# A change to a kernel

A Trainium2 kernel in raw Bass. Each change is traced through the code before it is run; then its result is given, and at the end why.

## The inputs

From the reference program:

~~~python
kernel_name = 'mk_xattn_ffn_d2_seqx_r4_fa2ed1'
~~~

The reference program's inputs, by name, type and shape:

~~~text
x: float32 [4, 1024, 256]
ctx_768: float32 [4, 77, 192]
mask_BxS2_bk0: bool [4, 77]
mask_BxS2_bf1: bool [4, 77]
L0_xattn_ln_x_g: float32 [192]
L0_xattn_ln_x_b: float32 [192]
L0_xattn_ln_l_g: float32 [256]
L0_xattn_ln_l_b: float32 [256]
L0_xattn_qn_g: float32 [64]
L0_xattn_kn_g: float32 [64]
L0_xattn_Wq: float32 [256, 256]
L0_xattn_Wkv: float32 [512, 192]
L0_xattn_Wlkv: float32 [512, 256]
L0_xattn_Wo: float32 [256, 256]
L0_xattn_bo: float32 [256]
L0_ffn_router_w: float32 [8, 256]
L0_ffn_w1: float32 [8, 1024, 256]
L0_ffn_b1: float32 [8, 1024]
L0_ffn_w2: float32 [8, 256, 1024]
L0_ffn_b2: float32 [8, 256]
L1_xattn_Wq: float32 [256, 256]
L1_xattn_Wk: float32 [192, 256]
L1_xattn_Wv: float32 [192, 256]
L1_xattn_Wo: float32 [256, 256]
L1_ffn_gate_w: float32 [256, 8]
L1_ffn_w1: float32 [8, 256, 512]
L1_ffn_w2: float32 [8, 256, 512]
L1_ffn_w3: float32 [8, 512, 256]
~~~

## The kernel

This version passes the check below. Parts that the changes do not touch are left out, as marked.

~~~python
from contextlib import ExitStack
import concourse.bass as bass
from concourse import mybir
F32 = mybir.dt.float32
F16 = mybir.dt.float16
I32 = mybir.dt.int32
U32 = mybir.dt.uint32
U8 = mybir.dt.uint8
ALU = mybir.AluOpType
ACT = mybir.ActivationFunctionType
AX = mybir.AxisListType
P = 128
B = 4
S = 1024
T = B * S // P
TB = S // P
D = 256
# ... lines 18 to 23 left out
H0, HD0 = 4, 64
# ... lines 25 to 29 left out
WS = 64.0
# ... lines 31 to 35 left out
    def sb(self, name, shape, dt=F32):
        return self.stack.enter_context(self.nc.sbuf_tensor(name, shape, dt))
    def ps(self, name, shape, dt=F32):
        return self.stack.enter_context(self.nc.psum_tensor(name, shape, dt))
    def sem(self, name):
        handle = self.nc.alloc_semaphore(name=name)
        self.own.append(handle)
        return handle
# ... lines 44 to 49 left out
def setup(nc, mem, g):
# ... lines 51 to 58 left out
    g.gain = mem.sb("gain", [P, HD0])
# ... lines 60 to 73 left out
def attention0_inputs(nc, g, a):
    with ExitStack() as st:
# ... lines 76 to 79 left out
        mv = m.sb("mv_c", [M, B, 2])
        ve = m.sb("ve_c", [M, B])
        rstd = m.sb("rstd_c", [M, B])
# ... lines 83 to 88 stand in the diff
        rn = m.sb("rn_c", [M, B * H0])
        kn = m.sb("kn_c", [M, B * H0, HD0])
        khl = m.sb("khl_c", [M, 2, B * H0, HD0], F16)
        mask = m.sb("mask_c", [M, B], U8)
        gq = m.sb("gq_row", [P, HD0])
        gk = m.sb("gk_row", [P, HD0])
# ... lines 95 to 106 left out
        v_step, p_step = m.sem("c_v_step"), m.sem("c_p_step")
        t_done, ev, kv_done, sq_done = m.sem("c_t_done"), m.sem("c_ev"), m.sem("c_kv"), m.sem("c_sq")
        x_step, ld_next = m.sem("c_x"), m.sem("ld_next")
# ... lines 110 to 115 stand in the diff
        def _(sp):
            sp.dma_start(ctx[:], a["ctx"].rearrange("b m d -> m b d")).then_inc(ld_ctx, 16)
            sp.wait_ge(ld_w, 32)
# ... lines 119 to 126 stand in the diff
            sp.wait_ge(ld_next, 16 * 5)
            for arrived in g.x_in:
                sp.wait_ge(arrived, 16)
        @block.scalar
        def _(act):
# ... lines 132 to 145 left out
            act.copy(g.ctxT[:, 0, :, 0:M], tr[:, 0, 0:B * M].rearrange("p (b m) -> p b m", b=B)).then_inc(ev, 1)
            act.copy(g.ctxT[0:DC - P, 1, :, 0:M],
# ... lines 148 to 150 left out
            act.activation(lnT[:, 0], tr[:, 2, 0:B * M].rearrange("p (b m) -> p b m", b=B), ACT.Identity,
                           bias=bx[:, 0:1], scale=gx[:, 0:1]).then_inc(ev, 1)
            act.activation(lnT[0:DC - P, 1], tr[0:DC - P, 3, 0:B * M].rearrange("p (b m) -> p b m", b=B),
                           ACT.Identity, bias=bx[0:DC - P, 1:2], scale=gx[0:DC - P, 1:2]).then_inc(ev, 1)
# ... lines 155 to 160 stand in the diff
                own_v = tr[0:M, b // 2, b % 2 * D:b % 2 * D + D].rearrange("p (h o d) -> p h o d", o=2, d=HD1)
                for o in range(2):
                    act.copy(g.v1[:, b, o:H1:2, o * HD1:(o + 1) * HD1], own_v[:, :, o, :]).then_inc(v1_ev, 1)
            act.wait_ge(v_step, 16)
            act.copy(khl[:, 0], kn[:]).then_inc(hi_done, 1)
            act.wait_ge(kt_done, 1)
            t16 = tr[:].bitcast(F16)
            for n in range(2):
                act.copy(g.kctx[:, n, :, 0:M],
# ... lines 170 to 172 left out
        def _(pool):
# ... lines 174 to 192 left out
            pool.tensor_tensor(rn[:], ss[:], g.neghalf[0:M, 0:B * H0], ALU.pow).then_inc(p_step, 1)
# ... lines 194 to 197 left out
        def _(dve):
# ... lines 199 to 209 left out
            dve.tensor_scalar(ve[:], mv[:, :, 1], LN_EPS, None, ALU.add).then_inc(v_step, 1)
            dve.wait_ge(p_step, 3)
            for b in range(B):
                dve.tensor_scalar(zc[:, b, :], ctx[:, b, :], mv[:, b, 0:1], rstd[:, b:b + 1],
                                  ALU.subtract, ALU.mult).then_inc(v_step, 1)
# ... lines 215 to 217 left out
            dve.tensor_reduce(odd[:], own[:].rearrange("p (r o) -> p o r", o=2), AX.X, ALU.add).then_inc(k1_step, 1)
            dve.wait_ge(k1_step, 2)
            dve.tensor_scalar(g.bias1[:], mask1[:], 1.0, -MASKED, ALU.subtract, ALU.mult).then_inc(k1_step, 1)
            for b in range(B - 1):
                token_rows(b)
            dve.wait_ge(sq_done, 1)
            dve.tensor_reduce(ss[:], sq[:].rearrange("p b (h d) -> p (b h) d", d=HD0), AX.X,
                              ALU.add).then_inc(v_step, 1)
            dve.wait_ge(v_step, 14)
            dve.tensor_scalar(ss[:], ss[:], 1.0 / HD0, RMS_EPS ** 2, ALU.mult, ALU.max).then_inc(v_step, 1)
# ... lines 228 to 233 stand in the diff
                              kv[:, :, 0:D].rearrange("p b (h d) -> p b h d", d=HD0),
                              rn[:].rearrange("p (b h o) -> p b h o", b=B, o=1).to_broadcast([M, B, H0, HD0]),
# ... lines 236 to 241 left out
            dve.tensor_scalar(g.shift[:, B:B + 1], gabs[:], -float(HD0), None, ALU.mult).then_inc(v_step, 1)
            dve.tensor_scalar(g.shift[0:M, 0:B], mask[:], 1.0, -MASKED, ALU.subtract, ALU.mult).then_inc(v_step, 1)
            dve.wait_ge(v_step, 20)
            dve.tensor_scalar(g.shift[0:M, 0:B], g.shift[0:M, 0:B], g.shift[0:M, B:B + 1], None,
                              ALU.add).then_inc(v_step, 1)
            dve.wait_ge(hi_done, 1)
            dve.tensor_tensor(khl[:, 1], kn[:], khl[:, 0], ALU.subtract).then_inc(v_step, 1)
# ... lines 249 to 253 left out
            for b in range(B):
                for hg in range(2):
                    dve.tensor_tensor(g.k1[:, b, hg], kT1[:, hg, b:b + 1, :].to_broadcast([P, 2, M]),
                                      odd[:].rearrange("p (o n) -> p o n", n=1).to_broadcast([P, 2, M]),
# ... lines 258 to 263 stand in the diff
                for _ in range(n):
                    pe.matmul(kv[:, 0, :], g.ident16[:, 0:M], g.blank[:].bitcast(F16).rearrange("p c d -> p (c d)")[:, 0:2 * D],
# ... lines 266 to 283 left out
            for b in range(B):
                pe.matmul(kv[:, b, :], lnT[:, 0, b, :], wkv[:, 0, :], start=True, stop=False)
                last = pe.matmul(kv[:, b, :], lnT[0:DC - P, 1, b, :], wkv[0:DC - P, 1, :], start=False, stop=True)
# ... lines 287 to 307 left out
def summarise(dve, g, run, t0, t1, twice):
# ... lines 309 to 311 left out
    dve.tensor_tensor(tmp[:, 0, :], stats[:, :, 1], stats[:, :, 4], ALU.add).then_inc(steps, 1)
    dve.tensor_tensor(tmp[:, 1, :], stats[:, :, 1], stats[:, :, 4], ALU.subtract).then_inc(steps, 1)
    dve.tensor_tensor(tmp[:, 2, :], stats[:, :, 2], stats[:, :, 5], ALU.add).then_inc(steps, 1)
# ... lines 315 to 318 left out
    dve.scalar_tensor_tensor(tmp[:, 0, :], tmp[:, 3, :], D / 4, tmp[:, 2, :], ALU.mult, ALU.add).then_inc(steps, 1)
    dve.wait_ge(steps, seen + 6)
    grow, eps = (1.0 + LN_EPS, LN_EPS ** 2) if twice else (1.0, LN_EPS)
    dve.tensor_scalar(ve, tmp[:, 0, :], grow / D, eps, ALU.mult, ALU.add).then_inc(steps, 1)
# ... lines 323 to 325 left out
def attention0(nc, g, a):
    HALF = S // 2
    KT = TB + 1
    UNITS = 4
    STEPS = UNITS * KT
# ... lines 331 to 335 left out
    pieces_at = {(b, j): 2 + len(BESIDE) * b + i for b in range(B - 1) for i, j in enumerate(BESIDE)}
    pieces_at.update({(B - 1, j): TB * B - 3 + i for i, j in enumerate((5, 9, 13))})
    ROWS_AFTER = 4
    with ExitStack() as st:
# ... lines 340 to 345 stand in the diff
        rn = m.sb("rn0", [P, 2, 2 * H0])
        qk = m.sb("qk0", [P, 2, 2 * H0, HD0])
        hl = m.sb("hl0", [P, 2, 2, 2 * H0, HD0], F16)
        turned = m.sb("turned", [P, 2, 2, 2, 2, KEYS], F16)
        v = m.sb("v0", [P, 2, KT, D])
        pr = m.sb("probs", [P, 4, 2, HALF])
# ... lines 352 to 357 stand in the diff
        split = m.sb("w_split0", [P, 2, 2, PIECE], F16)
        lo = m.ps("lower_banks", [P, 4, 512])
# ... lines 360 to 363 left out
        t3 = [hi[:].bitcast(F16)[:, i, :].rearrange("p (h t) -> p h t", t=P) for i in range(2)]
        zT_turn = hi[:, 0, 0:2 * P].rearrange("p (k t) -> p k t", k=2)
        pden = hi[:, 1, :]
        py = hi[:, 1, :].rearrange("p (c d) -> p c d", c=2)
# ... lines 368 to 370 left out
        def qk_bank(t):
            return lo[:, 1 + t % 3, :] if t < TB else mid[:, 1, :]
        def v_bank(t):
            return mid[:, t % 2, 0:D] if t < TB else hi[:, 1, 0:D]
        def parts_bank(t):
            return t3[t % 2] if t < TB else t3[0]
        def y_bank(x):
            return spare_py if x == UNITS * B - 1 else py
        def queries(b, part, pair):
            return turned[:, b % 2, 0, part, pair, :]
        def keys(b, part, pair):
            return turned[:, b % 2, 1, part, pair, :]
        z_done, t1_done, e1_done, mm_done = m.sem("l_z"), m.sem("l_t1"), m.sem("l_e1"), m.sem("l_mm")
        sq_done, v_ev, ss_done, rn_done, qk_done = m.sem("l_sq"), m.sem("l_v"), m.sem("l_ss"), m.sem("l_rn"), m.sem("l_qk")
        hi_done, lo_done, t3_done, e3_done = m.sem("l_hi"), m.sem("l_lo"), m.sem("l_t3"), m.sem("l_e3")
        n_done, bo_done, vc_done = m.sem("l_n"), m.sem("l_bo"), m.sem("l_vc")
# ... lines 387 to 392 stand in the diff
        second_kept = m.sem("a_second")
        recycle(nc, g, m)
# ... lines 395 to 398 left out
        def pipeline(stages):
            for s in range(-1, TB + LAG):
                for stage, lag, start in stages:
                    if start <= s - lag < TB:
                        stage(s - lag)
        def turned_at(b, j):
            return b < B - 1 and j % 2 == 0 and j // 2 < TB
        def projected_at(b, j):
            return b < B - 1 and j % 2 == 1 and 0 < j < 2 * TB
        def parted_at(b, j):
            return b < B - 1 and j % 2 == 1 and 0 <= (j - 3) // 2 < TB
        DEN_AT = {0: -1, 6: 0, 10: 1, 16: 2}
        OUT_AT = {2: -2, 4: -1, 12: 0, 14: 1}
        def den_of(b, j):
            u = UNITS * b + DEN_AT[j] if j in DEN_AT else -1
            return u if u >= 0 else None
        def out_of(b, j):
            x = UNITS * b + OUT_AT[j] if j in OUT_AT else -1
            return x if x >= 0 else None
        def units_before(b, j):
            return UNITS * b - 1 + sum(at < j for at in DEN_AT)
# ... lines 420 to 422 left out
        def _(sp):
# ... lines 424 to 441 left out
            def x_rows(b):
                sp.wait_ge(x_done, UNITS * (b + 1))
# ... lines 444 to 464 left out
        def _(pe):
            def turn_z(t):
                pe.wait_ge(z_done, t + 1)
                if 1 <= t < TB:
                    pe.wait_ge(e1_done, t)
                if t >= TB:
                    pe.wait_ge(e3_done, t if t % TB == 0 else t - 1)
                for k in range(2):
# ... lines 473 to 479 stand in the diff
                if 2 <= t < TB:
                    pe.wait_ge(v_ev, t - 1)
                if t >= TB:
# ... lines 483 to 492 stand in the diff
                pe.wait_ge(lo_done, t + 1)
                if 2 <= t < TB:
                    pe.wait_ge(e3_done, t - 1)
                if t >= TB:
                    pe.wait_ge(e1_done, t + 1 if t % TB == TB - 1 else t + 2)
                for what in range(2):
                    for part in range(2):
                        for pair in range(2):
                            h = what * H0 + 2 * pair
                            last = pe.transpose(parts_bank(t)[:, 4 * what + 2 * part + pair, :],
                                                hl[:, t % 2, part, h:h + 2, :].rearrange("p o d -> p (o d)"), g.ident16[:])
                last.then_inc(t3_done, 1)
            def scores(n):
                b, s = divmod(n, STEPS)
                u, k = divmod(s, KT)
                half, pair = divmod(u, 2)
                if n >= 2:
                    pe.wait_ge(e_done, n - 1)
                else:
                    pe.wait_ge(e1_done, TB)
                    pe.wait_ge(qk_done, TB - 1 + n)
# ... lines 514 to 517 left out
                for product, (kp, qp) in enumerate(((0, 0), (0, 1), (1, 0))):
                    for j in range(2):
                        dims = slice(j * HD0, (j + 1) * HD0)
                        last = pe.matmul(sc[0:rows(k), n % 2, j, :], keys(b, kp, pair)[dims, k * P:k * P + rows(k)],
                                         queries(b, qp, pair)[dims, half * HALF:(half + 1) * HALF],
                                         start=(product == 0), stop=(product == 2))
                last.then_inc(s_done, 1)
            def values(n):
                b, s = divmod(n, STEPS)
                u, k = divmod(s, KT)
                pair = u % 2
                pe.wait_ge(e_done, n + 1)
                if n == 0:
                    pe.wait_ge(v_ev, TB)
                if k == 0 and n > 0:
                    pe.wait_ge(ou_done, UNITS * b + u)
                for j in range(2):
                    h = 2 * pair + j
                    last = pe.matmul(po[j * HD0:(j + 1) * HD0, :], v[0:rows(k), b % 2, k, h * HD0:(h + 1) * HD0],
                                     pr[0:rows(k), n % 4, j, :], start=(k == 0), stop=(k == KT - 1))
                last.then_inc(pv_done, 1)
            def denominators(u, tile, added):
                pe.wait_ge(acc_done, TB * (u + 1))
                pe.wait_ge(v_ev, tile)
                if u > 0:
                    pe.wait_ge(r_done, u)
                if added > 0:
                    pe.wait_ge(x_done, added)
                for j in range(2):
                    last = pe.matmul(pden[j * HD0:(j + 1) * HD0, :], g.ones[:, 0:HD0], acc[:, u % 2, j, :],
# ... lines 548 to 554 stand in the diff
                    pe.wait_ge(x_done, x)
# ... lines 556 to 563 stand in the diff
                if turned_at(b, j):
                    turn_z(tile)
                if den_of(b, j) is not None:
                    denominators(den_of(b, j), tile, outputs_before(b, j))
                if out_of(b, j) is not None:
                    output(out_of(b, j), tile, units_before(b, j))
                if projected_at(b, j):
                    if units_before(b, j) > 0:
                        pe.wait_ge(r_done, units_before(b, j))
                    if outputs_before(b, j) > 0:
                        pe.wait_ge(x_done, outputs_before(b, j))
                    project(tile)
                if parted_at(b, j):
                    turn_parts(TB * (b + 1) + (j - 3) // 2)
            turn_z(0)
            turn_z(1)
            project(0)
            project(1)
            pipeline([(turn_z, 0, 2), (project, 1, 2), (turn_parts, 4, 0),
                      (lambda l: l >= TB - 2 and scores(l - TB + 2), 3, 0)])
            for b in range(B):
                for j in range(SLOTS):
                    n = STEPS * b + 2 * j
                    if n:
                        scores(n + 1)
                    if n + 2 < STEPS * B:
                        scores(n + 2)
                    values(n)
                    between(b, j)
                    values(n + 1)
            denominators(UNITS * B - 1, TB * B, UNITS * B - 2)
            output(UNITS * B - 2, TB * B, UNITS * B)
            output(UNITS * B - 1, TB * B, UNITS * B)
            pe.wait_ge(x_done, UNITS * B)
        @block.scalar
        def _(act):
# ... lines 600 to 616 stand in the diff
                    act.wait_ge(t3_done, t - 1)
                act.copy(hl[:, t % 2, 0], qk[:, t % 2]).then_inc(hi_done, 1)
            def parts_out(t):
                act.wait_ge(t3_done, t + 1)
                at = t % TB * P
                act.copy(turned[:, t // TB % 2, :, :, :, at:at + P].rearrange("p w f n t -> p (w f n) t"), parts_bank(t)
                         ).then_inc(e3_done, 1)
            def weight_high(q):
                act.wait_ge(w_ld[q % 2], 16 * (q // 2) + 16)
                act.wait_ge(w_kept[q % 2], 16 * (q // 2) + 16)
                act.mul(split[:, q % 2, 0, :], raw[:, q % 2, :], WS).then_inc(w_hi, 1)
# ... lines 628 to 640 left out
            def product_out(u):
                act.wait_ge(pv_done, KT * (u + 1))
                if u >= 2:
                    act.wait_ge(o_done, u - 1)
                act.copy(raw_o[:, u % 2, :], po).then_inc(ou_done, 1)
            def inverse(u):
                act.wait_ge(den_done, u + 1)
                if u >= 2:
                    act.wait_ge(o_done, u - 1)
# ... lines 650 to 655 stand in the diff
            squares(1)
            pipeline([(high, 3, 0), (gain_and_shift, 0, 2), (squares, 1, 2), (parts_out, 4, 0),
                      (lambda l: l in pieces_head and weight_high(pieces_head[l]), 1, 0),
                      (lambda l: l >= TB - 2 and exponentials(l - TB + 2), 4, 0)])
            for b in range(B):
                for j in range(SLOTS):
                    n = STEPS * b + 2 * j
                    tile = TB * (b + 1) + j // 2
                    if n:
                        exponentials(n + 1)
                    if parted_at(b, j):
                        high(TB * (b + 1) + (j - 3) // 2)
                    if n + 2 < STEPS * B:
                        exponentials(n + 2)
                    if (2 * j + 1) % KT == 0:
                        product_out(UNITS * b + (2 * j + 1) // KT - 1)
                    if turned_at(b, j):
                        gain_and_shift(tile)
                    if den_of(b, j) is not None:
                        inverse(den_of(b, j))
                    if projected_at(b, j):
# ... lines 677 to 687 stand in the diff
                pool.wait_ge(ss_done, 2 * t + 2)
                pool.tensor_tensor(rn[:, i, :], ss[:, i, :], g.neghalf[:, 0:2 * H0], ALU.pow).then_inc(rn_done, 1)
                pool.wait_ge(z_done, t + 1)
                pool.tensor_tensor(g.x[:, t, :], g.x[:, t, :], bo[:], ALU.add).then_inc(bo_done, 1)
            for b in range(B):
                pool.wait_ge(mm_done, b * TB + 1)
# ... lines 694 to 700 left out
        def _(dve):
            def center(t):
                if t >= 2:
                    dve.wait_ge(t1_done, t - 1)
                dve.tensor_scalar(z[:, t % 2, :], g.x[:, t, :], g.mean[:, t:t + 1], g.rstd[:, t:t + 1],
                                  ALU.subtract, ALU.mult).then_inc(z_done, 1)
            def sums(t):
                i = t % 2
                dve.wait_ge(sq_done, t + 1)
                dve.tensor_reduce(ss[:, i, :], sq[:, i, :].rearrange("p (h d) -> p h d", d=HD0), AX.X,
                                  ALU.add).then_inc(ss_done, 1)
                dve.wait_ge(ss_done, 2 * t + 1)
                dve.tensor_scalar(ss[:, i, :], ss[:, i, :], 1.0 / HD0, RMS_EPS ** 2, ALU.mult, ALU.max).then_inc(ss_done, 1)
            def norm(t):
                i = t % 2
# ... lines 716 to 728 stand in the diff
                dve.tensor_tensor(hl[:, i, 1], qk[:, i], hl[:, i, 0], ALU.subtract).then_inc(lo_done, 1)
            def sum_up(n):
# ... lines 731 to 734 left out
                if k == 1:
                    if U >= 2:
                        dve.wait_ge(den_done, U - 1)
                    dve.tensor_tensor(acc[:, U % 2], pr[:, (n - 1) % 4], pr[:, n % 4], ALU.add).then_inc(acc_done, 1)
                else:
                    dve.wait_ge(acc_done, TB * U + k - 1)
                    r = rows(k)
                    dve.tensor_tensor(acc[0:r, U % 2], acc[0:r, U % 2], pr[0:r, n % 4], ALU.add).then_inc(acc_done, 1)
# ... lines 743 to 758 stand in the diff
            def weight_low(q):
                dve.wait_ge(w_hi, q + 1)
                dve.scalar_tensor_tensor(split[:, q % 2, 1, :], raw[:, q % 2, :], WS, split[:, q % 2, 0, :],
# ... lines 762 to 768 stand in the diff
            for b in range(B):
# ... lines 770 to 775 stand in the diff
                        center(tile + 1)
                    if parted_at(b, j):
                        low(TB * (b + 1) + (j - 3) // 2)
                    if projected_at(b, j - 1):
# ... lines 780 to 787 stand in the diff
                        sums(tile)
                    if (b, j) in pieces_at:
                        weight_low(pieces_at[b, j])
                    if (b, j) == (B - 1, 6):
                        dve.wait_ge(st_done, LAST)
# ... lines 793 to 799 stand in the diff
def hold(eng, g, sem, value):
    eng.wait_ge(sem, value)
# ... lines 802 to 820 left out
def route(nc, g, layer):
# ... lines 822 to 825 left out
    with ExitStack() as st:
# ... lines 827 to 838 left out
        after, ecol, odd_col = m.sb(nm("after"), [P, NT, E]), m.sb(nm("ecol"), [P, NT]), m.sb(nm("odd_col"), [P, NT])
# ... lines 840 to 931 left out
        def _(act):
            def copy_out(t):
# ... lines 934 to 936 left out
                act.copy(zTs[:, t % 2], pz[t % 2][:, 0:2, :]).then_inc(ev, 1)
            def token_high(t):
                if t % TB == 0:
                    act.wait_ge(g.x_home, 16 * (B * layer + t // TB + 1))
                act.copy(parts[:, t, 0:D], z[:, t % R, :]).then_inc(hi_done, 1)
# ... lines 942 to 954 left out
            for n in range(0, SETS, 2):
# ... lines 956 to 965 left out
                act.activation(lane_hot[0][:], apart[:], ACT.Relu, bias=g.ones[:, 0:1], scale=-1.0).then_inc(lane_act, 1)
# ... lines 967 to 971 left out
        def _(dve):
            def center(t):
                if t >= R:
                    dve.wait_ge(t_done, t - R + 1)
                dve.tensor_scalar(z[:, t % R, :], g.x[:, t, :], g.mean[:, t:t + 1], g.rstd[:, t:t + 1],
                                  ALU.subtract, ALU.mult).then_inc(z_done, 1)
# ... lines 978 to 986 left out
            def choose(b):
# ... lines 988 to 999 left out
                dve.tensor_tensor(wk[:, ts, :], oh0[:, ts, :], oh1[:, ts, :], ALU.add).then_inc(chosen, 1)
                if b == B - 1:
                    dve.wait_ge(chosen, B)
                    for e in range(E):
                        dve.tensor_tensor_scan(passed[:, 1:T + 1, e], g.ones[:, 0:T], wk[:, :, e], 0.0,
                                               ALU.mult, ALU.add).then_inc(scanned, 1)
                step(dve.tensor_tensor(l2[:, ts, :], lg[:, ts, :], over_e(m0[:, ts], TB), ALU.subtract))
                dve.tensor_tensor(sm[:, ts], m1[:, ts], m0[:, ts], ALU.subtract).then_inc(shifted, 1)
# ... lines 1008 to 1102 left out
def experts(nc, g, a, layer):
# ... lines 1104 to 1127 left out
    with ExitStack() as st:
# ... lines 1129 to 1142 left out
        py = [m.ps(nm(f"pyt{i}"), [P, 2, D]) for i in range(C)]
# ... lines 1144 to 1306 left out
        def _(act):
            def weight_high(j):
                act.wait_ge(w_ld[j % 2], 16 * (j // 2 + 1))
                act.wait_ge(w_kept[j % 2], 16 * (j // 2 + 1))
                act.mul(split[:, j % 2, 0, :], raw[:, j % 2, :], WS).then_inc(w_hi, 1)
# ... lines 1312 to 1323 left out
            def high(i, q):
                n = len(units(i)) // cols[i] * blocks[i] + q
                act.wait_ge(g_done if layer else act_done, n + 1)
                if q == 0 and finished(i):
                    act.wait_ge(dn_done, finished(i))
                act.copy(hh[:, i % 2, per[i] * q:per[i] * q + per[i], 0:cols[i] * P],
                         parted(hidden(gt if layer else h32, n), i)).then_inc(hi_done, 1)
# ... lines 1331 to 1342 left out
        def _(dve):
            def weight_low(j):
                dve.wait_ge(w_hi, j + 1)
                dve.scalar_tensor_tensor(split[:, j % 2, 1, :], raw[:, j % 2, :], WS, split[:, j % 2, 0, :],
                                         ALU.mult, ALU.subtract).then_inc(w_lo, 1)
# ... lines 1348 to 1360 left out
            def low(i, q):
                n = len(units(i)) // cols[i] * blocks[i] + q
                if q == 0 and finished(i):
                    dve.wait_ge(dn_done, finished(i))
                dve.wait_ge(hi_done, n + 1)
                own = (slice(None), i % 2, slice(per[i] * q, per[i] * q + per[i]), slice(0, cols[i] * P))
                dve.tensor_tensor(hl[own], parted(hidden(gt if layer else h32, n), i), hh[own], ALU.subtract
                                  ).then_inc(lo_done, 1)
            def result(i):
# ... lines 1370 to 1375 left out
                for c in range(cols[i]):
# ... lines 1377 to 1379 left out
                    if layer == 0:
                        dve.scalar_tensor_tensor(ysb[:, i % 2, c:c + 1, :], y[:, 0:1, :], 1.0 / WS,
                                                 b2[:, bass.ds(e, 1), :], ALU.mult, ALU.add).then_inc(ybias, 1)
# ... lines 1383 to 1407 left out
def attention1(nc, g, a, at):
# ... lines 1409 to 1413 left out
    with ExitStack() as st:
# ... lines 1415 to 1423 left out
        oT = m.sb("oT1", [P, 2, P])
# ... lines 1425 to 1435 left out
        s_done, add_done, max_done, sub_done, e_done = (m.sem("b_" + n) for n in ("s", "add", "max", "sub", "e"))
        sum_done, r_done, n_done = (m.sem("b_" + n) for n in ("sum", "r", "n"))
        pt_done, pt_ev, v_done, o_done, o_ev, y_done, x_done, st_done = (
# ... lines 1439 to 1455 left out
        def _(sp):
# ... lines 1457 to 1465 left out
            for b in range(B):
                sp.wait_ge(x_done, TB * (b + 1))
# ... lines 1468 to 1471 left out
        def _(pe):
# ... lines 1473 to 1476 left out
            def body(base, b0, c, live):
# ... lines 1478 to 1505 left out
                if live(d):
# ... lines 1507 to 1509 left out
                    if d > 0:
                        pe.wait_ge(x_done, t)
# ... lines 1512 to 1518 left out
                    last.then_inc(o_done, 1)
# ... lines 1520 to 1533 left out
                if live(d):
# ... lines 1535 to 1539 left out
                    last.then_inc(y_done, 1)
            steps(pe, body)
        @block.scalar
        def _(act):
# ... lines 1544 to 1547 left out
            act.dma_start(at.wo[:], a["Wo1"].rearrange("(k p) n -> p k n", p=P)).then_inc(ld_o, 16)
            def body(base, b0, c, live):
# ... lines 1550 to 1556 left out
                if live(c):
                    t = base + c
                    act.wait_ge(t_done, t + 1)
                    act.copy(zT[:], front[:, 0:2, :]).then_inc(zT_ev, 1)
                d = c - LAG
                if live(d):
                    t = base + d
                    for n in range(4):
                        act.wait_ge(pt_done, 4 * t + n + 1)
                        act.copy(pT[:, d % 2, 4 * n:4 * n + 4, :], pt[:, n % 2]).then_inc(pt_ev, 1)
                if live(c):
                    t = base + c
                    act.wait_ge(q_done, t + 1)
                    act.copy(qT[:], front[:, 2:4, :]).then_inc(q_ev, 1)
                if live(d):
                    act.wait_ge(o_done, base + d + 1)
                    act.copy(oT[:].rearrange("p n t -> p (n t)"), back[:, 0:2 * P]).then_inc(o_ev, 1)
# ... lines 1574 to 1586 left out
        def _(pool):
            def body(base, b0, c, live):
# ... lines 1589 to 1599 left out
                if live(c - 1):
                    i = (c - 1) % SLOT
                    pool.wait_ge(max_done, base + c)
                    pool.tensor_tensor(s[:, i], s[:, i], per_key(mx[:, i, :]), ALU.subtract).then_inc(sub_done, 1)
            steps(pool, body)
        @block.vector
        def _(dve):
            def center(base, c):
# ... lines 1608 to 1612 left out
                dve.tensor_scalar(z[:, c % 2:c % 2 + 1, :], g.x[:, bass.ds(t, 1), :], mv[:, i, 0:1],
                                  rstd[:, i:i + 1], ALU.subtract, ALU.mult).then_inc(z_done, 1)
# ... lines 1615 to 1617 left out
            def with_eps(base, c):
                t, i = base + c, c % R
                dve.wait_ge(agg_done, t + 1)
                dve.tensor_scalar(ve[:, i:i + 1], mv[:, i, 1:2], LN_EPS, None, ALU.add).then_inc(ve_done, 1)
# ... lines 1622 to 1626 left out
            def body(base, b0, c, live):
# ... lines 1628 to 1630 left out
                if live(c - 1):
# ... lines 1632 to 1637 left out
                    dve.tensor_tensor(s[:, i].rearrange("p (n j) m -> p n j m", n=C),
                                      psc[:, :, 0:4 * M].rearrange("p n (j m) -> p n j m", m=M),
                                      at.bias[:, bass.ds(b0 + (c - 1) // TB, 1), :].rearrange("p (n o) m -> p n o m", n=1)
                                      .to_broadcast([P, C, 4, M]), ALU.add).then_inc(add_done, 1)
                d = c - LAG - 1
                if live(d):
                    t = base + d
                    dve.wait_ge(y_done, t + 1)
                    xt = g.x[:, bass.ds(t, 1), :]
                    dve.tensor_tensor(xt, xt, back[:, 0:D].rearrange("p (o d) -> p o d", o=1), ALU.add).then_inc(x_done, 1)
                    dve.wait_ge(x_done, t + 1)
                    dve.bn_stats(g.stats[:, bass.ds(t, 1), :], xt).then_inc(st_done, 1)
                if live(c - 3):
                    i, t = (c - 3) % SLOT, base + c - 3
                    dve.wait_ge(e_done, t + 1)
                    dve.tensor_reduce(sm[:, i, :], s[:, i], AX.X, ALU.add).then_inc(sum_done, 1)
# ... lines 1654 to 1695 left out
def program(nc, a, out):
# ... lines 1697 to 1700 left out
    g.zrows = nc.dram_tensor("token_parts", [B * S + SPARE, 2 * D], F16, kind="Internal").ap()
    g.rows = [nc.dram_tensor("token_rows", [B * S + SPARE, D], F32, kind="Internal").ap(), out]
    g.spare = [r[B * S:B * S + SPARE, :] for r in g.rows]
    g.parts = [nc.dram_tensor(f"weight_parts{i}", [P, 2, E, n], F16, kind="Internal").ap()
               for i, n in enumerate((4 * PIECE, 3 * PIECE))]
# ... lines 1706 to 1712 left out
    with ExitStack() as whole:
        mem = Mem(nc, whole)
        setup(nc, mem, g)
        with ExitStack() as st:
# ... lines 1717 to 1719 left out
            g.v1 = m.sb("v1_made", [M, B, H1, 32])
            g.bias1 = m.sb("bias1_made", [P, B, M])
# ... lines 1722 to 1732 stand in the diff
        def block_of(w, part, e, offset, n):
            return w[:, part, bass.ds(e, 1), offset:offset + n].rearrange("p o n -> p (o n)")
        with ExitStack() as st:
            wB = Mem(nc, st).sb("weights_b", [P, 2, E, (F0 // P) * D], F16)
# ... lines 1737 to 1742 left out
        with ExitStack() as st:
# ... lines 1744 to 1749 left out
            at.wo = m.sb("wo1", [P, 2, D])
            attention1(nc, g, a, at)
        g.phase = "e1_"
        with ExitStack() as st:
            w3 = Mem(nc, st).sb("weights_3", [P, 2, E, (F1 // P) * D], F16)
# ... lines 1755 to 1770 left out
~~~

## The check

Each version is built for the chip and then run in the instruction-level simulator with its race detector on. The run must end, and the outputs must be finite and agree with the reference within bounds. A version can fail by a data race, a semaphore race, a deadlock, NaN or inf, wrong values, a read of memory that it has not written, or a refusal by the build. The simulator fills memory that was never written with NaN and refuses most reads of bytes that still belong to an earlier tile.

## Change 1, to the kernel above

~~~diff
--- before.py
+++ after.py
@@ -83,6 +83,8 @@
         lnT = m.sb("lnT_c", [P, 2, B, M])
         gx = m.sb("gx", [P, 2])
         bx = m.sb("bx", [P, 2])
+        wqkv = m.sb("wqkv", [P, 2, 3 * D])
+        wo0 = m.sb("wo0", [P, 2, D])
         wkv = m.sb("wkv", [P, 2, 2 * D])
         sq = m.sb("sq_c", [M, B, D])
         ss = m.sb("ss_c", [M, B * H0])
@@ -110,6 +112,7 @@
         hi_done, kt_done, kt_ev = m.sem("c_hi"), m.sem("c_ktd"), m.sem("c_ktev")
         ld_second, made, v1_mm, k1_mm = m.sem("k_ld"), m.sem("k_made"), m.sem("k_vmm"), m.sem("k_kmm")
         v1_ev, k1_step, k1_done = m.sem("k_vev"), m.sem("k_step"), m.sem("k_bd")
+        w_high, w_low = m.sem("c_w_high"), m.sem("c_w_low")
         recycle(nc, g, m)
         block = st.enter_context(nc.Block())
         @block.sync
@@ -119,8 +122,8 @@
             for i in range(B):
                 sp.dma_start(g.x[:, i * TB:(i + 1) * TB, :],
                              a["x"][i * S:(i + 1) * S, :].rearrange("(t p) d -> p t d", p=P)).then_inc(g.x_in[i], 16)
-            sp.dma_start(g.wqkv[:], a["WqkvT"].rearrange("(k p) n -> p k n", p=P)).then_inc(ld_next, 16)
-            sp.dma_start(g.wo[:], a["WoT"].rearrange("(k p) n -> p k n", p=P)).then_inc(ld_next, 16)
+            sp.dma_start(wqkv[:], a["WqkvT"].rearrange("(k p) n -> p k n", p=P)).then_inc(ld_next, 16)
+            sp.dma_start(wo0[:], a["WoT"].rearrange("(k p) n -> p k n", p=P)).then_inc(ld_next, 16)
             sp.dma_start(g.gl[:], a["ln_l_g"].rearrange("(k p) -> p k", p=P), allow_slow_non_contiguous=True).then_inc(ld_next, 16)
             sp.dma_start(g.bl[:], a["ln_l_b"].rearrange("(k p) -> p k", p=P), allow_slow_non_contiguous=True).then_inc(ld_next, 16)
             sp.dma_start(g.bo[:], a["bo"].partition_broadcast(P)).then_inc(ld_next, 16)
@@ -155,6 +158,9 @@
             act.wait_ge(kv_done, 1)
             act.activation(sq[:], kv[:, :, 0:D], ACT.Square).then_inc(sq_done, 1)
             act.copy(g.vctx[:], kv[:, :, D:2 * D]).then_inc(sq_done, 1)
+            act.wait_ge(ld_next, 16 * 5)
+            act.mul(g.wqkv[:, 0], wqkv[:], WS).then_inc(w_high, 1)
+            act.mul(g.wo[:, 0], wo0[:], WS).then_inc(w_high, 1)
             act.wait_ge(v1_mm, 1)
             act.wait_ge(made, 1)
             for b in range(B):
@@ -228,6 +234,9 @@
             token_rows(B - 1)
             dve.wait_ge(x_step, T)
             summarise(dve, g, 1, 0, T, True)
+            dve.wait_ge(w_high, 2)
+            dve.scalar_tensor_tensor(g.wqkv[:, 1], wqkv[:], WS, g.wqkv[:, 0], ALU.mult, ALU.subtract).then_inc(w_low, 1)
+            dve.scalar_tensor_tensor(g.wo[:, 1], wo0[:], WS, g.wo[:, 0], ALU.mult, ALU.subtract).then_inc(w_low, 1)
             dve.wait_ge(p_step, 4)
             dve.wait_ge(sq_done, 2)
             dve.tensor_tensor(kn[:].rearrange("p (b h) d -> p b h d", b=B),
@@ -258,6 +267,7 @@
                                       ALU.mult).then_inc(k1_done, 1)
             dve.wait_ge(k1_done, 2 * B)
             dve.wait_ge(v_step, 22)
+            dve.wait_ge(w_low, 2)
         @block.tensor
         def _(pe):
             def keep_going(n):
@@ -340,6 +350,7 @@
         m = Mem(nc, st)
         z = m.sb("z0", [P, 2, D])
         lnT = m.sb("lnT0", [P, 2, 2, P])
+        ln16 = m.sb("ln_parts", [P, 2, 2, 2, P], F16)
         w, gl, bl, bo, wo = g.wqkv, g.gl, g.bl, g.bo, g.wo
         sq = m.sb("sq0", [P, 2, 2 * D])
         ss = m.sb("ss0", [P, 2, 2 * H0])
@@ -352,6 +363,7 @@
         acc = m.sb("acc", [P, 2, 2, HALF])
         raw_o = m.sb("raw_o", [P, 2, HALF])
         oT = m.sb("oT0", [P, 2, HALF])
+        o16 = m.sb("o_parts", [P, 2, 2, HALF], F16)
         rden = m.sb("rden", [P, 2, HALF])
         cshift = m.sb("cshift", [M, B])
         raw = m.sb("w_raw0", [P, 2, PIECE])
@@ -387,6 +399,7 @@
         s_done, e_done, pv_done = m.sem("a_s"), m.sem("a_e"), m.sem("a_pv")
         acc_done, den_done, r_done, inv_done = m.sem("a_acc"), m.sem("a_den"), m.sem("a_r"), m.sem("a_inv")
         ou_done = m.sem("a_ou")
+        ln_hi, ln_lo, o_hi, o_lo = m.sem("l_lnhi"), m.sem("l_lnlo"), m.sem("a_ohi"), m.sem("a_olo")
         o_done, y_done, x_done, st_done = m.sem("a_o"), m.sem("a_y"), m.sem("a_x"), m.sem("a_st")
         w_ld, w_kept = ([m.sem(f"a_{n}{i}") for i in range(2)] for n in ("w_ld", "w_kept"))
         w_hi, w_lo = m.sem("a_w_hi"), m.sem("a_w_lo")
@@ -473,7 +486,8 @@
                     last = pe.transpose(zT_of(t)[:, k, :], z[:, t % 2, k * P:(k + 1) * P], g.ident[:])
                 last.then_inc(t1_done, 1)
             def project(t):
-                pe.wait_ge(e1_done, t + 1)
+                pe.wait_ge(ln_hi, t + 1)
+                pe.wait_ge(ln_lo, t + 1)
                 if 3 <= t < TB:
                     pe.wait_ge(qk_done, t - 2)
                     pe.wait_ge(sq_done, t - 2)
@@ -483,10 +497,11 @@
                     pe.wait_ge(qk_done, t)
                     pe.wait_ge(sq_done, t)
                     pe.wait_ge(v_ev, t)
-                for k in range(2):
-                    pe.matmul(qk_bank(t), lnT[:, t % 2, k, :], w[:, k, 0:2 * D], start=(k == 0), stop=(k == 1))
-                for k in range(2):
-                    last = pe.matmul(v_bank(t), lnT[:, t % 2, k, :], w[:, k, 2 * D:], start=(k == 0), stop=(k == 1))
+                for bank, columns in ((qk_bank(t), slice(0, 2 * D)), (v_bank(t), slice(2 * D, 3 * D))):
+                    for k in range(2):
+                        for product, (lp, wp) in enumerate(((0, 0), (0, 1), (1, 0))):
+                            last = pe.matmul(bank, ln16[:, t % 2, lp, k, :], w[:, wp, k, columns],
+                                             start=(k == 0 and product == 0), stop=(k == 1 and product == 2))
                 last.then_inc(mm_done, 1)
             def turn_parts(t):
                 pe.wait_ge(hi_done, t + 1)
@@ -548,7 +563,8 @@
                                      start=True, stop=True)
                 last.then_inc(den_done, 1)
             def output(x, tile, inverted):
-                pe.wait_ge(o_done, 2 * (x // 2) + 2)
+                pe.wait_ge(o_hi, 2 * (x // 2) + 2)
+                pe.wait_ge(o_lo, 2 * (x // 2) + 2)
                 pe.wait_ge(v_ev, tile)
                 pe.wait_ge(r_done, inverted)
                 if 0 < x < UNITS * B - 1:
@@ -556,8 +572,9 @@
                 for c in range(2):
                     tok = (2 * (x % 2) + c) * P
                     for pair in range(2):
-                        last = pe.matmul(y_bank(x)[:, c, :], oT[:, pair, tok:tok + P], wo[:, pair, :],
-                                         start=(pair == 0), stop=(pair == 1))
+                        for product, (op, wp) in enumerate(((0, 0), (0, 1), (1, 0))):
+                            last = pe.matmul(y_bank(x)[:, c, :], o16[:, op, pair, tok:tok + P], wo[:, wp, pair, :],
+                                             start=(pair == 0 and product == 0), stop=(pair == 1 and product == 2))
                 last.then_inc(y_done, 1)
             def between(b, j):
                 tile = min(TB * (b + 1) + j // 2, TB * B)
@@ -600,17 +617,21 @@
             def gain_and_shift(t):
                 act.wait_ge(t1_done, t + 1)
                 if t >= 2:
-                    act.wait_ge(mm_done, t - 1)
+                    act.wait_ge(ln_lo, t - 1)
                 for k in range(2):
                     last = act.activation(lnT[:, t % 2, k, :], zT_of(t)[:, k, :], ACT.Identity, bias=bl[:, k:k + 1],
                                           scale=gl[:, k:k + 1])
                 last.then_inc(e1_done, 1)
+                act.wait_ge(e1_done, t + 1)
+                if t >= 2:
+                    act.wait_ge(mm_done, t - 1)
+                act.copy(ln16[:, t % 2, 0], lnT[:, t % 2]).then_inc(ln_hi, 1)
             def squares(t):
                 act.wait_ge(mm_done, t + 1)
                 if t >= 2:
                     act.wait_ge(ss_done, 2 * t - 2)
-                act.activation(sq[:, t % 2, :], qk_bank(t), ACT.Square).then_inc(sq_done, 1)
-                act.copy(v[:, t // TB % 2, t % TB, :], v_bank(t)).then_inc(v_ev, 1)
+                act.activation(sq[:, t % 2, :], qk_bank(t), ACT.Square, scale=1.0 / WS).then_inc(sq_done, 1)
+                act.mul(v[:, t // TB % 2, t % TB, :], v_bank(t), 1.0 / WS).then_inc(v_ev, 1)
             def high(t):
                 act.wait_ge(n_done, t + 1)
                 if t >= 2:
@@ -650,6 +671,11 @@
                 act.activation(rden[:, u % 2, :], pden, ACT.Ln).then_inc(r_done, 1)
                 act.wait_ge(r_done, u + 1)
                 act.activation(rden[:, u % 2, :], rden[:, u % 2, :], ACT.Exp, scale=-1.0).then_inc(inv_done, 1)
+            def output_high(u):
+                act.wait_ge(o_done, u + 1)
+                if u >= 2:
+                    act.wait_ge(y_done, 2 * (u // 2))
+                act.copy(o16[:, 0, u % 2], oT[:, u % 2]).then_inc(o_hi, 1)
             gain_and_shift(0)
             gain_and_shift(1)
             squares(0)
@@ -677,11 +703,14 @@
                         squares(tile)
                     if (b, j) in pieces_at:
                         weight_high(pieces_at[b, j])
+                    if den_of(b, j - 1) is not None:
+                        output_high(den_of(b, j - 1))
                     if parted_at(b, j):
                         parts_out(TB * (b + 1) + (j - 3) // 2)
                     if (2 * j + 2) % KT == 0:
                         product_out(UNITS * b + (2 * j + 2) // KT - 1)
             inverse(UNITS * B - 1)
+            output_high(UNITS * B - 1)
         @block.gpsimd
         def _(pool):
             def root(t, i):
@@ -716,13 +745,16 @@
                 dve.wait_ge(rn_done, t + 1)
                 if t >= 2:
                     dve.wait_ge(hi_done, t - 1)
-                dve.tensor_tensor(qk[:, i], qk_bank(t).rearrange("p (h d) -> p h d", d=HD0),
-                                  rn[:, i, :].rearrange("p (h o) -> p h o", o=1).to_broadcast([P, 2 * H0, HD0]),
-                                  ALU.mult).then_inc(qk_done, 1)
+                dve.scalar_tensor_tensor(qk[:, i], qk_bank(t).rearrange("p (h d) -> p h d", d=HD0), 1.0 / WS,
+                                         rn[:, i, :].rearrange("p (h o) -> p h o", o=1).to_broadcast([P, 2 * H0, HD0]),
+                                         ALU.mult, ALU.mult).then_inc(qk_done, 1)
                 dve.wait_ge(qk_done, t + 1)
                 dve.tensor_tensor(qk[:, i, 0:H0, :], qk[:, i, 0:H0, :],
                                   g.gain[:].rearrange("p (o d) -> p o d", o=1).to_broadcast([P, H0, HD0]),
                                   ALU.mult).then_inc(n_done, 1)
+            def ln_low(t):
+                dve.wait_ge(ln_hi, t + 1)
+                dve.tensor_tensor(ln16[:, t % 2, 1], lnT[:, t % 2], ln16[:, t % 2, 0], ALU.subtract).then_inc(ln_lo, 1)
             def low(t):
                 i = t % 2
                 dve.wait_ge(hi_done, t + 1)
@@ -743,16 +775,17 @@
             def normalise(u):
                 dve.wait_ge(inv_done, u + 1)
                 dve.wait_ge(ou_done, u + 1)
-                if u % 2 == 0 and u > 0:
-                    dve.wait_ge(y_done, u)
                 dve.tensor_tensor(oT[:, u % 2, :], raw_o[:, u % 2, :], rden[:, u % 2, :], ALU.mult).then_inc(o_done, 1)
+            def output_low(u):
+                dve.wait_ge(o_hi, u + 1)
+                dve.tensor_tensor(o16[:, 1, u % 2], oT[:, u % 2], o16[:, 0, u % 2], ALU.subtract).then_inc(o_lo, 1)
             def residual(x):
                 b, i = divmod(x, UNITS)
                 dve.wait_ge(bo_done, TB * b + TB)
                 dve.wait_ge(y_done, x + 1)
                 t = b * TB + 2 * i
                 xt = g.x[:, t:t + 2, :]
-                dve.tensor_tensor(xt, xt, y_bank(x), ALU.add).then_inc(x_done, 1)
+                dve.scalar_tensor_tensor(xt, y_bank(x), 1.0 / WS, xt, ALU.mult, ALU.add).then_inc(x_done, 1)
                 dve.wait_ge(x_done, x + 1)
                 for c in range(2):
                     dve.bn_stats(g.stats[:, t + c, :], g.x[:, t + c, :]).then_inc(st_done, 1)
@@ -762,7 +795,9 @@
                                          ALU.mult, ALU.subtract).then_inc(w_lo, 1)
             center(0)
             center(1)
-            pipeline([(center, -1, 2), (low, 3, 0), (norm, 2, 0), (sums, 1, 0),
+            ln_low(0)
+            ln_low(1)
+            pipeline([(center, -1, 2), (low, 3, 0), (norm, 2, 0), (ln_low, 0, 2), (sums, 1, 0),
                       (lambda l: l in pieces_head and weight_low(pieces_head[l]), 1, 0)])
             center(TB)
             sum_up(1)
@@ -770,6 +805,10 @@
                 for j in range(SLOTS):
                     n = STEPS * b + 2 * j
                     tile = TB * (b + 1) + j // 2
+                    if den_of(b, j - 1) is not None:
+                        normalise(den_of(b, j - 1))
+                    if den_of(b, j - 2) is not None:
+                        output_low(den_of(b, j - 2))
                     if n:
                         sum_up(n + 1)
                     if projected_at(b, j) and tile + 1 < TB * (b + 2):
@@ -780,8 +819,8 @@
                         norm(tile - 1)
                     if n + 2 < STEPS * B:
                         sum_up(n + 2)
-                    if den_of(b, j - 1) is not None:
-                        normalise(den_of(b, j - 1))
+                    if turned_at(b, j):
+                        ln_low(tile)
                     if out_of(b, j) is not None:
                         residual(out_of(b, j))
                     if projected_at(b, j):
@@ -793,7 +832,9 @@
                         summarise(dve, g, 2, 0, LAST, False)
                 if b < B - 2:
                     center(TB * (b + 2))
+            output_low(UNITS * B - 2)
             normalise(UNITS * B - 1)
+            output_low(UNITS * B - 1)
             residual(UNITS * B - 2)
             residual(UNITS * B - 1)
             dve.wait_ge(st_done, T)
@@ -1722,11 +1763,11 @@
             g.kctx = m.sb("kctx", [P, 2, 2 * B, MP], F16)
             g.vctx = m.sb("vctx", [M, B, D])
             g.blank = m.sb("blank", [P, C, D])
-            g.wqkv = m.sb("wqkv", [P, 2, 3 * D])
+            g.wqkv = m.sb("wqkv_parts", [P, 2, 2, 3 * D], F16)
             g.gl = m.sb("gl", [P, 2])
             g.bl = m.sb("bl", [P, 2])
             g.bo = m.sb("bo_row", [P, D])
-            g.wo = m.sb("wo0", [P, 2, D])
+            g.wo = m.sb("wo_parts", [P, 2, 2, D], F16)
             attention0_inputs(nc, g, a)
             attention0(nc, g, a)
         wA = mem.sb("weights_a", [P, 2, E, 2 * F0], F16)
~~~

### Trace

1. Hunks in order.
- Inputs stage: F32 `wqkv` (6144 B per partition) and `wo0` (2048 B) become local; semaphores `w_high`, `w_low`.
- SP loads go to the local buffers under `ld_next`.
- ACT writes `g.wqkv[:, 0]`, `g.wo[:, 0]`. DVE writes `[:, 1]` of each. The closing DVE wait adds `w_low` 2.
- `attention0`: `ln16` (2048 B), `o16` (4096 B); semaphores `ln_hi`, `ln_lo`, `o_hi`, `o_lo`.
- PE: `project` and `output` use three F16 products each, with new waits.
- ACT: `gain_and_shift` adds a copy; `squares` is rescaled; `output_high(u)` is new, called at `den_of(b, j - 1)` and after the loop.
- DVE: `norm` and `residual` are rescaled; `ln_low` and `output_low` are new; `normalise` moves to the top of the slot and loses its `y_done` wait; `output_low` is called at `den_of(b, j - 2)`, and for the last two units after the loop.
- `program`: `g.wqkv`, `g.wo` become F16 `[P, 2, 2, …]`, the same bytes as before.

2. Do the weight parts exist before they are read? ACT runs `act.wait_ge(ld_next, 16 * 5)`, the full count of the five DMAs that use it, so both local buffers have landed. DVE waits `w_high` 2 before subtracting, and SP does not depend on ACT here beyond the `ld_w` 32 that it waits for before its loads. `dve.wait_ge(w_low, 2)` ends the DVE part of the block before `attention0` reads the weights. Shapes agree: `g.wqkv[:, 0]` is `[P, 2, 768]`, `g.wo[:, 0]` is `[P, 2, 256]`. This part holds.

3. Are the new operands legal? The matmuls pair F16 with F16 into F32 PSUM. `start` is set only at k 0, product 0 and `stop` only at k 1, product 2, so each bank keeps one accumulation group. In `norm` and `residual` just one tensor comes from PSUM, within the skill's PSUM page rule of at most one tensor input from there for VectorE. The WS factor is divided out in `squares`, `v`, `qk` and `residual`. The space total cannot be formed from printed lines; growth in `attention0` is 6 KiB.

4. Does the head pipeline move? For t = 0 and 1: `center`, `turn_z`, `gain_and_shift` (ends with `ln_hi`), `ln_low`, `project`. At s = 2, ACT's `gain_and_shift(2)` waits `t1_done` 3, `ln_lo` 1, `mm_done` 1; DVE has issued `center(2)` at s = 1 and `ln_low(0)` before the pipeline. DVE at s = 2 runs `norm(0)`, needing `rn_done` 1, fed by `sums(0)` at s = 1, and then `ln_low(2)` waits `ln_hi` 3. ACT's `squares(1)` before its pipeline needs `mm_done` 2, reached from `ln_lo` 2. At s = 3, DVE's `low(0)` waits `hi_done` 1 from ACT's `high(0)`, first in ACT's stage list. No cycle appears.

5. Is `lnT` or `ln16` overwritten early? `lnT[:, t % 2]` is rewritten after `ln_lo` t - 1, the count for tile t - 2; `ln16[:, t % 2, 0]` after `mm_done` t - 1, likewise. `ln_low(t)` follows `ln_hi` t + 1, which itself follows that `mm_done`. The ring is covered.

6. How many slots does a batch have? `KT` = 8 + 1 = 9 and `STEPS` = 4 · 9 = 36. Each slot issues `values(n)` and `values(n + 1)` with `n = STEPS * b + 2 * j`, so covering 36 steps once needs `SLOTS` = 18, j = 0 to 17. The line defining `SLOTS` is left out, but the stepping fixes it: a 19th slot would repeat steps 0 and 1 of the next batch.

7. On which slots do the output calls of one batch fall? `DEN_AT = {0: -1, 6: 0, 10: 1, 16: 2}`.
- `denominators`: j = 0, 6, 10, 16 for units 4b - 1, 4b, 4b + 1, 4b + 2.
- `normalise` and `output_high` at j - 1: slots 1, 7, 11, 17. All lie in the range.
- `output_low` at j - 2: slots 2, 8, 12 and 18. Slot 18 does not exist.
Could j = 0 or 1 of the next batch pick it up? There j - 2 is -2 or -1, not a key of `DEN_AT`, so `den_of` returns None. The call after the loop, `output_low(UNITS * B - 2)`, serves unit 14 alone. Units 2, 6 and 10 get no `output_low` anywhere.

8. Does batch 0 pass without it? In slot 7, DVE runs `normalise(0)` and ACT runs `output_high(0)`; slot 8 gives `o_lo` 1. Slot 11 gives `normalise(1)` and `o_hi` 2; slot 12 gives `o_lo` 2. PE at (0, 12) runs `output(0)`, which waits `2 * (0 // 2) + 2` = 2 on both: met. `output(1)` at (0, 14) wants 2 again: met. In slot 17, `normalise(2)` runs, then `output_high(2)` waits `y_done` 2, already delivered, and gives `o_hi` 3. `o_lo` stays 2.

9. What happens in batch 1? At (1, 0) PE issues `denominators(3)` and ACT `inverse(3)`. At (1, 1) DVE runs `normalise(3)`, `o_done` 4, and ACT `output_high(3)`, `o_hi` 4. At (1, 2) DVE runs `output_low(3)`, so `o_lo` is 3. PE at (1, 2): `out_of(1, 2)` = 4 - 2 = 2, so `output(2)` waits `pe.wait_ge(o_lo, 2 * (x // 2) + 2)` = 4. The value is 3.

10. Can a later increment supply the fourth? The next one is `output_low(4)` at DVE slot (1, 8). Before it, in the same slot (1, 2), DVE reaches `residual(out_of(b, j))`, that is `residual(2)`, which runs `dve.wait_ge(y_done, x + 1)` = 3. `y_done` is 2, and only `output(2)` on PE raises it to 3. PE waits on `o_lo` 4, DVE waits on `y_done` 3, and each holds the other's increment behind its wait. Neither queue can skip the wait, so the cycle is closed on every schedule.

11. Remaining places. `normalise(u)` without its `y_done` wait rewrites `oT[:, u % 2]`, last read by `output_high(u - 2)` and `output_low(u - 2)`. For u = 2, DVE already waited `o_hi` 1 in `output_low(0)`, and that subtract, which precedes on DVE, is chained through `o_lo` only to PE; DVE's own order and the skill's flush between VectorE ops make it a minor matter. For u = 4 the skipped `output_low(2)` would also leave `o16[:, 1, 0]` with unit 0's low part, but execution never reaches that use, because `output(2)` is the blocked instruction.

12. Weighing. The weight split, the three products and the head pipeline hold on the printed lines. The missing `output_low` for unit 2 is certain: its slot, 18, lies beyond the loop. A wrong value from the stale low half would come only after the wait that never passes. The forecast is a hang at (1, 2), PE in `output(2)` and DVE in `residual(2)`, with ACT and the other engines stopping behind them.

Verdict before the run: it deadlocks (chance of passing: 3 in 100).

### Result

The version deadlocked.

~~~text
DeadlockException: Deadlock detected!
simulate(): machine quiescent with 21 timeline(s) still parked — deadlock:
  core 0 I-1519: parked on SemWait { wait: SyncWait { sync_type: semaphore, id: 162, ant_name: Some("a_olo"), wait_mode: sem_ge_imm, wait_value: Some(4), wait_reg: None }, receive_overhead_ns: 12 }
  core 0 I-3902: parked on SemWait { wait: SyncWait { sync_type: semaphore, id: 151, ant_name: Some("a_s"), wait_mode: sem_ge_imm, wait_value: Some(44), wait_reg: None }, receive_overhead_ns: 4 }
  core 0 I-406: parked on SemWait { wait: SyncWait { sync_type: semaphore, id: 172, ant_name: Some("a_w_lo"), wait_mode: sem_ge_imm, wait_value: Some(13), wait_reg: None }, receive_overhead_ns: 0 }
  core 0 I-4817: parked on SemWait { wait: SyncWait { sync_type: semaphore, id: 141, ant_name: Some("l_ss"), wait_mode: sem_ge_imm, wait_value: Some(36), wait_reg: None }, receive_overhead_ns: 35 }
[cut]
~~~

## Trying a fix

Steps 7 to 10 found this fault. In the cut message, I-1519 is the wait for `a_olo` 4 in `output(2)`; `output_low` for unit 2 falls on slot 18, so the count stays 3. Units 6 and 10 share the slip. A repair supplies one call at each batch end.

~~~diff
--- before.py
+++ after.py
@@ -833,5 +833,5 @@
                 if b < B - 2:
                     center(TB * (b + 2))
-            output_low(UNITS * B - 2)
+                output_low(UNITS * b + 2)
             normalise(UNITS * B - 1)
             output_low(UNITS * B - 1)
~~~

`output_low` now runs for units 2, 6, 10 and 14 after slot 17, whose `output_high` needs only earlier `y_done` counts. Thus `o_lo` reaches 3 there and 4 at (1, 2), before `residual(2)`. It also precedes `normalise(4)`, and the wait of `residual(2)` for `y_done` 3, between the two, orders the rewrite of `oT`. Placing it after `center` leaves `turn_z(16)` supplied. The remaining risk is a wait in left-out lines or a value fault that the hang hid. Chance of passing: 87 in 100.

The patched version passed the check.

The run confirms that one `output_low` at each batch end cures the hang; the patched version was not run on a chip. It gives up no part of the change: the call for unit 14 moves into the loop, just before `normalise(UNITS * B - 1)` as before. The forecast's "needs only earlier `y_done` counts" is false: `output_high(2)` also waits `o_done` 3, which `normalise(2)` supplies earlier in slot 17.

## Why change 1 failed

The deciding rule comes from the code: a wait for a count hangs when no increment that can still be reached supplies it. Before the change `output` waited for `o_done`, which `normalise` raises. That call used the offset `den_of(b, j - 1)`, so key 16 of `DEN_AT` landed on slot 17, still inside the loop. A chip would hang on it too (not run).

The trace in hindsight. The forecast was right, by the right cause; steps 7 to 10 decided it.

Step 11 is false where it says the subtract is "chained through `o_lo` only to PE". `output(0)` waits `o_lo` 2 and then raises `y_done`, and DVE's `residual(0)` at (0, 12) waits `y_done` 1, so DVE is ordered behind `output_low(0)` before `normalise(2)` at slot 17. The flush that step 11 leans on instead is no support: the Trainium skill's VectorE page calls it a start-to-start gap and not a data-visibility fence, so the semaphore chain is what orders the two.

Step 3 is false where it says that "each bank keeps one accumulation group": `output` runs two groups, c 0 and c 1, in the one bank of `y_bank(x)`. They run one after the other on separate columns, and the second `start` clears written-bits and no data, so no sum is lost.

Step 6 rested on a left-out `SLOTS`; the wait at 4 agrees with 18, and so does the pass of the patched version. The stale low part that step 11 named goes in the patched version, which runs `output_low(2)`. Step 2's claim that "SP does not depend on ACT here" rests partly on left-out lines.

To carry over. When a call is placed by a slot offset such as `den_of(b, j - 2)`, add the offset to the largest key and check that the sum is still a slot of the loop. Where it is not, check that every batch gets the call elsewhere, not the last one alone, and before any wait that needs its count.
